# A change to a kernel

A Trainium2 kernel in raw Bass for eight cores. Each change is traced through the code before it is run; then its result is given, and at the end why.

## The inputs

From the reference program:

~~~python
kernel_name = 'mk_decoder_preln_d4_seqx_r8_377e0e'
~~~

The reference program's inputs, by name, type and shape, before any split over the cores:

~~~text
x: float32 [2, 512, 128]
ctx_1024: float32 [2, 77, 128]
mask_BxSxS2_ik1: int32 [2, 512, 77]
mask_Bx1xSxS2_ik1: int32 [2, 1, 512, 77]
mask_BxS_bf1: bool [2, 512]
L0_attn_W: float32 [384, 128]
L0_attn_b: float32 [384]
L0_xattn_gamma: float32 [128]
L0_xattn_beta: float32 [128]
L0_ffn_w1: float32 [8, 128, 128]
L0_ffn_w2: float32 [8, 128, 128]
L0_ffn_w3: float32 [8, 128, 128]
L0_ffn_ws1: float32 [128, 32]
L0_ffn_ws2: float32 [128, 32]
L0_ffn_ws3: float32 [32, 128]
L0_ffn_wr: float32 [128, 8]
L1_attn_Wq: float32 [128, 128]
L1_attn_bq: float32 [128]
L1_attn_Wk: float32 [128, 128]
L1_attn_bk: float32 [128]
L1_attn_Wv: float32 [128, 128]
L1_attn_bv: float32 [128]
L1_attn_Wo: float32 [128, 128]
L1_attn_bo: float32 [128]
L1_attn_head_gates: float32 [16]
L1_attn_rel_bias: float32 [127, 16]
L1_xattn_Wq: float32 [128, 128]
L1_xattn_bq: float32 [128]
L1_xattn_Wk: float32 [128, 128]
L1_xattn_bk: float32 [128]
L1_xattn_Wv: float32 [128, 128]
L1_xattn_bv: float32 [128]
L1_xattn_Wo: float32 [128, 128]
L1_xattn_bo: float32 [128]
L1_ffn_W1: float32 [8, 128, 512]
L1_ffn_b1: float32 [8, 512]
L1_ffn_W2: float32 [8, 512, 128]
L1_ffn_b2: float32 [8, 128]
L1_ffn_Wg: float32 [128, 8]
L1_ffn_bg: float32 [8]
L2_attn_W_hg: float32 [256, 128]
L2_xattn_attn_norm_w: float32 [2, 128]
L2_xattn_Wq: float32 [2, 128, 1024]
L2_xattn_Wk: float32 [2, 128, 1024]
L2_xattn_Wv: float32 [2, 128, 1024]
L2_xattn_Wo: float32 [2, 1024, 128]
L2_xattn_bo: float32 [2, 128]
L2_xattn_cross_norm_w: float32 [2, 128]
L2_xattn_cWq: float32 [2, 128, 1024]
L2_xattn_cWk: float32 [2, 128, 1024]
L2_xattn_cWv: float32 [2, 128, 1024]
L2_xattn_cWo: float32 [2, 1024, 128]
L2_xattn_cbo: float32 [2, 128]
L2_xattn_ff_norm_w: float32 [2, 128]
L2_xattn_ff_w1: float32 [2, 128, 512]
L2_xattn_ff_b1: float32 [2, 512]
L2_xattn_ff_w2: float32 [2, 512, 128]
L2_xattn_ff_b2: float32 [2, 128]
L2_xattn_norm_out_w: float32 [128]
L2_xattn_proj_w: float32 [128, 128]
L2_xattn_proj_b: float32 [128]
L2_ffn_w1: float32 [512, 128]
L2_ffn_b1: float32 [512]
L2_ffn_w2: float32 [128, 512]
L2_ffn_b2: float32 [128]
L3_attn_Wd: float32 [128, 128]
L3_attn_bd: float32 [128]
L3_attn_Wb: float32 [128, 16]
L3_attn_bb: float32 [16]
L3_attn_Wc: float32 [128, 16]
L3_attn_bc: float32 [16]
L3_attn_Wo: float32 [128, 128]
L3_attn_bo: float32 [128]
L3_attn_A: float32 [128, 16]
L3_xattn_Wq: float32 [128, 128]
L3_xattn_bq: float32 [128]
L3_xattn_Wk: float32 [128, 128]
L3_xattn_bk: float32 [128]
L3_xattn_Wv: float32 [128, 128]
L3_xattn_bv: float32 [128]
L3_xattn_Wo: float32 [128, 128]
L3_xattn_bo: float32 [128]
L3_ffn_w_gate: float32 [8, 128]
L3_ffn_w_in: float32 [8, 512, 128]
L3_ffn_w_out: float32 [8, 128, 512]
~~~

## The kernel

This version passes the check below. Parts that the changes do not touch are left out, as marked.

~~~python
from contextlib import ExitStack
import numpy as np
import concourse.bass as bass
from concourse import mybir
F32 = mybir.dt.float32
F32R = mybir.dt.float32r
BF16 = mybir.dt.bfloat16
I32 = mybir.dt.int32
U8 = mybir.dt.uint8
ALU = mybir.AluOpType
ACT = mybir.ActivationFunctionType
AXX = mybir.AxisListType.X
P = 128
CORES, BATCHES = 8, 2
SHARE = CORES // BATCHES
B, T, C = 1, 512, 128
NT = B * T // P
TB = T // P
KC = 77
H = 16
# ... lines 21 to 24 left out
BARS = (-(2.0 ** 111), -(2.0 ** 100), 2.0 ** 80)
# ... lines 26 to 28 left out
        self.sem = ctx.enter_context(nc.semaphore(name))
        self.base = 0
        self.count = 0
    def step(self):
        self.count += 1
        return 1
    def at(self, n):
        return self.base + n
# ... lines 37 to 40 left out
        self.sem = ctx.enter_context(nc.semaphore(name))
        self.count = 0
    def link(self, eng, ins):
        self.count += 1
        ins.then_inc(self.sem, 1)
        eng.wait_ge(self.sem, self.count)
# ... lines 47 to 50 left out
def wide(ap, n, axis):
    return ap.unsqueeze(axis).broadcast_to(list(ap.shape[:axis]) + [n] + list(ap.shape[axis:]))
# ... lines 53 to 64 left out
        self.sig = {n: Signal(nc, ctx, n) for n in self.SIGNALS}
        self.bank = [ctx.enter_context(nc.psum_tensor(f"bank{i}", [P, BANK], F32)) for i in range(8)]
        def sb(name, shape, dt=F32):
            return ctx.enter_context(nc.sbuf_tensor(name, shape, dt))
        self.x_sb = sb("x_sb", [P, NT, C])
# ... lines 70 to 72 left out
        self.xn_t = sb("xn_t", [P, B * T])
# ... lines 74 to 82 left out
    for _ in range(n):
        core.nc.tensor.matmul(bank[:], core.ident, core.warm, start=True, stop=True)
def normalise(core, src, ident, mean_free=True, weight=None, keep_rows=None, loads=(), tiles=TB, prefetch=None,
              also_pool=None):
    nc, sig = core.nc, core.sig
# ... lines 88 to 97 left out
            eng.wait_ge(sig["act_done"].sem, sig["act_done"].at(sum(t < n for t in others)))
# ... lines 99 to 146 left out
                    scale_row(nc.gpsimd, t).then_inc(sig["act_done"].sem, sig["act_done"].step())
# ... lines 148 to 168 left out
                        sig["act_done"].sem, sig["act_done"].step())
# ... lines 170 to 174 left out
def project(core, jobs, rope=None, prefetch=None, zeros=(), spread=None, idle=0):
    nc, sig = core.nc, core.sig
    NB, RING = 6, 4
# ... lines 178 to 185 left out
        elif i in by_act:
            eng.wait_ge(sig["act_done"].sem, sig["act_done"].at(by_act.index(i) + 1))
        else:
            eng.wait_ge(sig["prod_done"].sem, sig["prod_done"].at(by_dve.index(i) + 1))
    with nc.Block() as block:
# ... lines 191 to 203 left out
                        sig["raw_ready"].sem, sig["raw_ready"].step())
# ... lines 205 to 209 left out
                    sig["mm_done"].sem, sig["mm_done"].step())
# ... lines 211 to 217 left out
        def _(act):
            for i in by_act:
                dst, lhs, rhs, col, add, _ = plain[i]
                act.wait_ge(sig["mm_done"].sem, sig["mm_done"].at(i + 1))
                if zeros:
                    act.wait_ge(sig["zeroed"].sem, sig["zeroed"].at(len(zeros)))
                src = core.bank[i % NB][:lhs.shape[-1], :rhs.shape[-1]]
                nc.scalar.activation(dst, src, ACT.Identity, bias=0.0 if col is None else col).then_inc(
                    sig["act_done"].sem, sig["act_done"].step())
        @block.gpsimd
        def _(pool):
# ... lines 229 to 232 left out
            for n, i in enumerate(turned):
                dst = plain[i][0]
# ... lines 235 to 240 left out
        def _(dve):
# ... lines 242 to 244 left out
                dve.wait_ge(sig["mm_done"].sem, sig["mm_done"].at(i + 1))
# ... lines 246 to 252 left out
                dve.wait_ge(sig["raw_ready"].sem, sig["raw_ready"].at(n // 2 + 1))
# ... lines 254 to 258 left out
            def take(i):
                dst, lhs, rhs, col, add, _ = plain[i]
                dve.wait_ge(sig["mm_done"].sem, sig["mm_done"].at(i + 1))
                if zeros:
                    dve.wait_ge(sig["zeroed"].sem, sig["zeroed"].at(len(zeros)))
                src = core.bank[i % NB][:lhs.shape[-1], :rhs.shape[-1]]
                if add is not None:
                    ins = nc.vector.tensor_tensor(dst, src, add, ALU.add)
                elif col is None:
                    ins = nc.vector.tensor_copy(dst, src)
                else:
                    ins = nc.vector.tensor_scalar(dst, src, col, None, ALU.add)
                ins.then_inc(sig["prod_done"].sem, sig["prod_done"].step())
# ... lines 272 to 277 left out
            for i in range(len(plain)):
# ... lines 279 to 284 left out
                        swapped(n - 1)
                        swapped(n)
# ... lines 287 to 309 stand in the diff
                    sig["mm_done"].sem, sig["mm_done"].step())
            keep_busy(core, 3, core.bank[RING])
# ... lines 312 to 325 stand in the diff
                act.wait_ge(sig["k_taken"].sem, sig["k_taken"].at(g + 1))
                nc.scalar.activation(k_high[:, g % 2, :], k_whole[:, g % 2, :], ACT.Copy).then_inc(
                    sig["high_done"].sem, sig["high_done"].step())
        if also_pool is not None:
            @block.gpsimd
            def _(pool):
                also_pool(pool)
# ... lines 333 to 342 stand in the diff
                    dve.wait_ge(sig["high_done"].sem, sig["high_done"].at(2 * g + n + 1))
                    nc.vector.scalar_tensor_tensor(
                        out=dst[:, g, :], in0=high[:, g % 2, :].bitcast(F32), scalar=low_part[:, n:n + 1],
                        in1=src[:, g % 2, :], op0=ALU.mult, op1=ALU.add).then_inc(
# ... lines 347 to 355 left out
def causal_attention(core, ctx, q_of, k_of, v_of, dst, ident, wo, causal, prefetch=None, e_room=None, v_bias=None):
    nc, sig = core.nc, core.sig
    units = [(h, qt) for h in range(H) for qt in range(TB)]
    U = len(units)
# ... lines 360 to 367 left out
    o_t = core.xn_t
    room = core.xn[:].rearrange("p t c -> p (t c)")
    nmax, den, rden = (room[:, i * U:(i + 1) * U] for i in range(3))
    s_bank, t_bank, o_bank, y_bank = core.bank[0:4], core.bank[4:6], core.bank[6], core.bank[7]
# ... lines 372 to 375 left out
    out_at = {value_step(g) + 7: g for g in range(groups)}
# ... lines 377 to 380 left out
    with nc.Block() as block:
# ... lines 382 to 386 left out
        def _(pe):
# ... lines 388 to 396 left out
            def turn(u):
                h, qt = units[u]
                divided, done = (by_pool, sig["kept"]) if u in by_pool else (by_dve, sig["norm_rows"])
                pe.wait_ge(done.sem, done.at(divided.index(u) + 1))
                if u >= NT2:
                    pe.wait_ge(sig["turn_taken"].sem, sig["turn_taken"].at(u - NT2 + 1))
                for k in range(qt + 1):
                    ins = nc.tensor.transpose(t_bank[u % NT2][:, k * P:(k + 1) * P],
                                              e_sb[:, u % NE, k * P:(k + 1) * P], ident)
                ins.then_inc(sig["turn_done"].sem, sig["turn_done"].step())
            def values(g, k):
                if k == 0:
                    pe.wait_ge(sig["turn_taken"].sem, sig["turn_taken"].at(TB * JOINT * (g + 1)))
                    if g >= 1:
                        pe.wait_ge(sig["o_done"].sem, sig["o_done"].at(g))
                for h in range(JOINT * g, JOINT * (g + 1)):
                    row = (h * 32) % P
                    ins = nc.tensor.matmul(o_bank[row:row + 32, k * P:], v_of(h, k), e_t[:, h % NTS, k, k * P:],
                                           start=k == 0, stop=k == TB - 1)
                if k == TB - 1:
                    ins.then_inc(sig["pv_done"].sem, sig["pv_done"].step())
            def out(g):
                pe.wait_ge(sig["o_done"].sem, sig["o_done"].at(g + 1))
# ... lines 420 to 424 left out
                ins.then_inc(sig["out_done"].sem, sig["out_done"].step())
# ... lines 426 to 438 left out
                pool.wait_ge(sig["sum_turned"].sem, sig["sum_turned"].at(by_pool.index(u) + 1))
                nc.gpsimd.tensor_scalar(e, e, rden[:, u:u + 1], 1.0, ALU.mult, ALU.mult).then_inc(
                    sig["kept"].sem, sig["kept"].step())
        @block.vector
        def _(dve):
# ... lines 444 to 449 left out
            def divide(u):
                h, qt = units[u]
                dve.wait_ge(sig["exp_done"].sem, sig["exp_done"].at(u + 1))
                ins = nc.vector.reciprocal(rden[:, u:u + 1], den[:, u:u + 1])
                if u in by_pool:
                    ins.then_inc(sig["sum_turned"].sem, sig["sum_turned"].step())
                    return
                link(dve, ins)
                e = e_sb[:, u % NE, :(qt + 1) * P]
                nc.vector.tensor_scalar(e, e, rden[:, u:u + 1], None, ALU.mult).then_inc(
                    sig["norm_rows"].sem, sig["norm_rows"].step())
            def add(g):
                dve.wait_ge(sig["out_done"].sem, sig["out_done"].at(g + 1))
                if g >= 1:
                    dve.wait_ge(sig["out_added"].sem, sig["out_added"].at(g))
                rows = dst[:].rearrange("p t c -> p (t c)")
# ... lines 466 to 475 left out
        def _(act):
            def exps(u):
                h, qt = units[u]
                n = (qt + 1) * P
                act.wait_ge(sig["max_done"].sem, sig["max_done"].at(u + 1))
                if u >= NE:
                    act.wait_ge(sig["turn_done"].sem, sig["turn_done"].at(u - NE + 1))
                nc.scalar.activation(e_sb[:, u % NE, :n], s_bank[u % NS][:, :n], ACT.Exp, bias=nmax[:, u:u + 1],
                                     accum_out=den[:, u:u + 1]).then_inc(sig["exp_done"].sem, sig["exp_done"].step())
            def copy(u):
                h, qt = units[u]
                n = qt + 1
                act.wait_ge(sig["turn_done"].sem, sig["turn_done"].at(u + 1))
                if h >= NTS:
                    act.wait_ge(sig["pv_done"].sem, sig["pv_done"].at((h - NTS) // JOINT + 1))
                nc.scalar.activation(e_t[:, h % NTS, 0:n, qt * P:(qt + 1) * P],
                                     t_bank[u % NT2][:, :n * P].rearrange("p (k q) -> p k q", q=P), ACT.Copy).then_inc(
                    sig["turn_taken"].sem, sig["turn_taken"].step())
            def take(g):
                act.wait_ge(sig["pv_done"].sem, sig["pv_done"].at(g + 1))
                if g >= 1:
                    act.wait_ge(sig["out_done"].sem, sig["out_done"].at(g))
                nc.scalar.activation(o_t[:], o_bank[:], ACT.Identity, bias=v_bias[:, g:g + 1]).then_inc(
                    sig["o_done"].sem, sig["o_done"].step())
            for i in range(steps):
                if LAG <= i < U + LAG:
                    copy(i - LAG)
                if i < U:
                    exps(i)
# ... lines 505 to 511 stand in the diff
    NS, NW, NL, NET = 4, 10, 12, 8
    LATE = 7
    def sb(name, shape, dt=F32):
        return ctx.enter_context(nc.sbuf_tensor(f"{name}_{nc.next_id()}", shape, dt))
    s_sb, work, e_t = sb("t_s", [P, NW, T]), sb("t_work", [P, 2, T]), sb("t_et", [P, NET, TB, P])
    first_mask, second_mask, low_mask = (sb(n, [P, 2, T], BF16) for n in ("t_first", "t_second", "t_low"))
    unread = sb("t_unread", [P, T], BF16)
    best, least = sb("t_best", [P, NL, 32]), sb("t_least", [P, NL])
    count, whole, rest = sb("t_count", [P, U]), sb("t_whole", [P, BATCH]), sb("t_rest", [P, BATCH])
    early, fit = sb("t_early", [P, BATCH, 25]), sb("t_fit", [P, BATCH, 25])
# ... lines 522 to 528 stand in the diff
            def _(sp):
                prefetch(sp)
        @block.tensor
        def _(pe):
# ... lines 533 to 537 left out
            def scores(u):
                g, qt, j = units[u]
                rows = slice(32 * j, 32 * j + 32)
                nc.tensor.matmul(s_bank[u % NS][:], q[rows, g, qt * P:(qt + 1) * P], k[rows, g, :], start=False,
                                 stop=True).then_inc(sig["s_done"].sem, sig["s_done"].step())
            def bar_first(u):
                pe.wait_ge(sig["first_masked"].sem, sig["first_masked"].at(u + 1))
                nc.tensor.matmul(s_bank[u % NS][:], barred[0], first_mask[:, u % 2, :], start=False,
                                 stop=True, skip_group_check=True).then_inc(sig["first_barred"].sem, sig["first_barred"].step())
            def bar_second(u):
                pe.wait_ge(sig["second_masked"].sem, sig["second_masked"].at(u + 1))
                nc.tensor.matmul(s_bank[u % NS][:], barred[1], second_mask[:, u % 2, :], start=False,
                                 stop=True, skip_group_check=True).then_inc(sig["second_barred"].sem, sig["second_barred"].step())
# ... lines 551 to 556 stand in the diff
                    nc.tensor.matmul(t_bank[u % 2][:, c * P:(c + 1) * P], s_sb[:, u % NW, c * P:(c + 1) * P], ident,
                                     is_transpose=True, start=c == 0, stop=False)
                for c in range(TB):
                    ins = nc.tensor.matmul(t_bank[u % 2][:, c * P:(c + 1) * P], low_mask[:, u % 2, c * P:(c + 1) * P],
                                           barred[2], start=False, stop=c == TB - 1)
                ins.then_inc(sig["turn_done"].sem, sig["turn_done"].step())
            def values(b, c):
                g, qt = divmod(b, TB)
                if c == 0:
                    pe.wait_ge(sig["exp_done"].sem, sig["exp_done"].at(BATCH * (b + 1)))
                    if b == 0:
# ... lines 568 to 586 stand in the diff
                if 0 <= i - 2 < U:
                    bar_second(i - 2)
                if i + 1 < U:
                    place_bias(i + 1)
                    scores(i + 1)
                b, c = divmod(i - LATE - 4, BATCH)
                if 0 <= b < NB:
# ... lines 594 to 600 stand in the diff
                if i == U + 1:
# ... lines 602 to 621 stand in the diff
            listed = {}
            def first(u):
                dve.wait_ge(sig["s_taken"].sem, sig["s_taken"].at(u + 1))
                if u >= NL:
                    dve.wait_ge(sig["shifted"].sem, sig["shifted"].at(u - NL + 1))
                nc.vector.max(best[:, u % NL, 0:8], s_sb[:, u % NW, :]).then_inc(
                    sig["first_done"].sem, sig["first_done"].step())
            def second(u):
                dve.wait_ge(sig["first_barred"].sem, sig["first_barred"].at(u + 1))
                nc.vector.max(best[:, u % NL, 8:16], s_bank[u % NS][:]).then_inc(
                    sig["second_done"].sem, sig["second_done"].step())
            def third(u):
                dve.wait_ge(sig["second_barred"].sem, sig["second_barred"].at(u + 1))
                link(dve, nc.vector.max(best[:, u % NL, 16:24], s_bank[u % NS][:]))
                nc.vector.match_replace(work[:, u % 2, :], best[:, u % NL, 16:24], s_bank[u % NS][:], -3.0e38).then_inc(
# ... lines 637 to 640 left out
            def smallest(b):
                at = BATCH * b % NL
                counted = count[:, BATCH * b:BATCH * (b + 1)]
                dve.wait_ge(sig["counted"].sem, sig["counted"].at(BATCH * (b + 1)))
# ... lines 645 to 648 left out
                link(dve, nc.vector.tensor_tensor(early[:, :, 8:25], wide(rest[:], 17, 2),
                                                  wide(need[:, 8:25], BATCH, 1), ALU.is_gt))
                dve.wait_ge(core.dve_chain.sem, listed[BATCH * (b + 1) - 1])
                link(dve, nc.vector.scalar_tensor_tensor(out=fit[:], in0=early[:], scalar=-1.0e37,
# ... lines 653 to 665 stand in the diff
                if 0 <= i - 1 < U:
                    second(i - 1)
                if 0 <= i - 2 < U:
                    third(i - 2)
                if 0 <= i - 3 < U:
# ... lines 671 to 683 stand in the diff
                pool.wait_ge(sig["s_taken"].sem, sig["s_taken"].at(u + 1))
                pool.wait_ge(sig["first_done"].sem, sig["first_done"].at(u + 1))
# ... lines 686 to 697 left out
            for i in range(U + 1):
                if i < U:
# ... lines 700 to 706 stand in the diff
        def _(act):
            def take_scores(u):
                act.wait_ge(sig["s_done"].sem, sig["s_done"].at(u + 1))
                if u >= NW:
                    act.wait_ge(sig["turn_done"].sem, sig["turn_done"].at(u - NW + 1))
                nc.scalar.activation(s_sb[:, u % NW, :], s_bank[u % NS][:], ACT.Copy).then_inc(
# ... lines 713 to 718 left out
            def prepare(u):
                s = s_sb[:, u % NW, :]
                act.wait_ge(sig["least_done"].sem, sig["least_done"].at(u // BATCH + 1))
                if u >= 2:
                    act.wait_ge(sig["turn_done"].sem, sig["turn_done"].at(u - 1))
                nc.scalar.activation(low_mask[:, u % 2, :], s, ACT.Relu, bias=least[:, u % NL:u % NL + 1],
                                     scale=-1.0).then_inc(sig["low_masked"].sem, sig["low_masked"].step())
                act.wait_ge(sig["low_masked"].sem, sig["low_masked"].at(u + 1))
                nc.scalar.activation(s, s, ACT.Identity, bias=best[:, u % NL, 0:1], scale=-1.0).then_inc(
                    sig["shifted"].sem, sig["shifted"].step())
            def exps(u):
                act.wait_ge(sig["turn_done"].sem, sig["turn_done"].at(u + 1))
                if u >= NET:
# ... lines 732 to 742 stand in the diff
                    number(i - 3)
                if 0 <= i - LATE - 1 < U:
                    exps(i - LATE - 1)
                if 0 <= i - LATE < U:
# ... lines 747 to 759 stand in the diff
    PAIRS = H // 2
    units = [(p, qt, h) for p in range(PAIRS) for qt in range(TB) for h in range(2)]
    U, PER, STEPS = len(units), 2 * TB, H * TB // 2
    NS, NE, NT2, NTS = 4, 8, 2, 4
    LAG = 2
    LAST = PAIRS - 1
# ... lines 766 to 768 left out
    o_t, last_t = core.xn_t, e_sb[:, 0, :]
    room = core.xn[:].rearrange("p t c -> p (t c)")
    least, den, rden = (room[:, i * U:(i + 1) * U] for i in range(3))
    s_bank, t_bank, o_bank, y_bank = core.bank[0:4], core.bank[4:6], core.bank[6], core.bank[7]
# ... lines 773 to 775 left out
    def rows(h):
# ... lines 777 to 779 left out
    with nc.Block() as block:
        @block.tensor
        def _(pe):
# ... lines 783 to 789 left out
            def turn(u):
                pe.wait_ge(sig["norm_rows"].sem, sig["norm_rows"].at(u + 1))
                if u >= NT2:
                    pe.wait_ge(sig["turn_taken"].sem, sig["turn_taken"].at(u - NT2 + 1))
                for c in range(TB):
                    ins = nc.tensor.transpose(t_bank[u % NT2][:, c * P:(c + 1) * P],
                                              e_sb[:, u % NE, c * P:(c + 1) * P], ident)
                ins.then_inc(sig["turn_done"].sem, sig["turn_done"].step())
            def values(p, c):
                if c == 0:
                    pe.wait_ge(sig["turn_taken"].sem, sig["turn_taken"].at(PER * (p + 1)))
                    if p >= 1:
                        pe.wait_ge(sig["o_done"].sem, sig["o_done"].at(p))
                for h in range(2):
                    at = (2 * p + h) * 64
                    ins = nc.tensor.matmul(o_bank[rows(h), :], v[:, c, at:at + 64], e_t[:, (2 * p + h) % NTS, c, :],
                                           start=c == 0, stop=c == TB - 1)
                if c == TB - 1:
                    ins.then_inc(sig["pv_done"].sem, sig["pv_done"].step())
# ... lines 809 to 817 left out
                ins.then_inc(sig["pv_done"].sem, sig["pv_done"].step())
            def out(p):
                pe.wait_ge(sig["o_done"].sem, sig["o_done"].at(p + 1))
# ... lines 821 to 825 left out
                ins.then_inc(sig["out_done"].sem, sig["out_done"].step())
            def last_out(half):
                pe.wait_ge(sig["o_done"].sem, sig["o_done"].at(LAST + half + 1))
# ... lines 829 to 832 left out
                    ins.then_inc(sig["y_done"].sem, sig["y_done"].step())
# ... lines 834 to 854 left out
                pool.wait_ge(sig["sum_turned"].sem, sig["sum_turned"].at(u + 1))
# ... lines 856 to 862 left out
                    dve.wait_ge(sig["turn_done"].sem, sig["turn_done"].at(u - NE + 1))
# ... lines 864 to 867 left out
            def divide(u):
                dve.wait_ge(sig["exp_done"].sem, sig["exp_done"].at(u + 1))
                nc.vector.reciprocal(rden[:, u:u + 1], den[:, u:u + 1]).then_inc(
                    sig["sum_turned"].sem, sig["sum_turned"].step())
# ... lines 872 to 876 left out
            dve.wait_ge(sig["y_done"].sem, sig["y_done"].at(1))
# ... lines 878 to 881 left out
            def exps(u):
                act.wait_ge(sig["s_taken"].sem, sig["s_taken"].at(u + 1))
                e = e_sb[:, u % NE, :]
                nc.scalar.activation(e, e, ACT.Exp, bias=least[:, u:u + 1], scale=-1.0,
                                     accum_out=den[:, u:u + 1]).then_inc(sig["exp_done"].sem, sig["exp_done"].step())
            def copy(u):
                p, qt, h = units[u]
                act.wait_ge(sig["turn_done"].sem, sig["turn_done"].at(u + 1))
                if p >= 2:
                    act.wait_ge(sig["pv_done"].sem, sig["pv_done"].at(p - 1))
# ... lines 892 to 894 left out
            def take(p):
                act.wait_ge(sig["pv_done"].sem, sig["pv_done"].at(p + 1))
                if p >= 1:
                    act.wait_ge(sig["out_done"].sem, sig["out_done"].at(p))
                nc.scalar.activation(o_t[:], o_bank[:], ACT.Copy).then_inc(sig["o_done"].sem, sig["o_done"].step())
            def last_take(half):
                act.wait_ge(sig["pv_done"].sem, sig["pv_done"].at(LAST + half + 1))
                nc.scalar.activation(last_t[:, queries(half)], last_bank[half][:, :T // 2], ACT.Copy).then_inc(
                    sig["o_done"].sem, sig["o_done"].step())
# ... lines 904 to 917 left out
    nc, sig = core.nc, core.sig
    def sb(name, shape, dt=F32):
        return ctx.enter_context(nc.sbuf_tensor(f"{name}_{nc.next_id()}", shape, dt))
    s_bank = core.bank[0]
    t_bank = (core.bank[4], core.bank[7])
    o_bank = core.bank[5]
    e_sb = sb("ce_sb", [P, G, KC])
    s_sb = sb("cs_sb", [P, G, KC])
# ... lines 926 to 928 left out
    rden = sb("crden", [P, G])
    o_sb = sb("co_sb", [P, G * C])
# ... lines 931 to 954 left out
                    ins.then_inc(sig["turn_done"].sem, sig["turn_done"].step())
            def values(u):
                if u >= 1:
                    pe.wait_ge(sig["o_done"].sem, sig["o_done"].at(u))
                pe.wait_ge(sig["turn_taken"].sem, sig["turn_taken"].at(NQ * (u + 1)))
                for g in range(G):
                    ins = nc.tensor.matmul(o_bank[:, g * C:(g + 1) * C], e_t[:KC, g, :],
                                           v_of(units[u], g), start=True, stop=True)
                ins.then_inc(sig["pv_done"].sem, sig["pv_done"].step())
# ... lines 964 to 987 left out
                dve.wait_ge(sig["pv_done"].sem, sig["pv_done"].at(u + 1))
                nc.vector.tensor_tensor(
                    o_sb[:].rearrange("p (g d) -> p g d", d=C), o_bank[:].rearrange("p (g d) -> p g d", d=C),
                    wide(rden[:], C, 2), ALU.mult).then_inc(sig["o_done"].sem, sig["o_done"].step())
                dve.wait_ge(sig["o_done"].sem, sig["o_done"].at(u + 1))
# ... lines 993 to 1001 left out
                    act.wait_ge(sig["turn_done"].sem, sig["turn_done"].at(NQ * u))
# ... lines 1003 to 1006 left out
                    act.wait_ge(sig["turn_done"].sem, sig["turn_done"].at(n + 1))
                    if u >= 1:
                        act.wait_ge(sig["pv_done"].sem, sig["pv_done"].at(u))
# ... lines 1010 to 1019 left out
def paired_context_attention(core, ctx, batches, q_of, k_pair, v_of, hd, dst, ident, wo, bo, mask=None,
                             prefetch=None):
    nc, sig = core.nc, core.sig
    units = [(b, p) for b in batches for p in range(H // 2)]
    U = len(units)
    per_group = 1 if hd == 64 else 2
    col = 64 if hd == 64 else 32
    BL = 2 * TB
# ... lines 1028 to 1030 left out
    s_sb = sb("p_s", [P, 2, BL, KC])
# ... lines 1032 to 1034 left out
    o_t = sb("p_ot", [P, 2, T])
    mx, den, rden = sb("p_mx", [P, U, BL]), sb("p_den", [P, U, BL]), sb("p_rden", [P, U, BL])
    t_bank, o_bank, y_bank = core.bank[4:6], core.bank[6], core.bank[7]
# ... lines 1038 to 1063 left out
                    ins.then_inc(sig["turn_done"].sem, sig["turn_done"].step())
            def values(u):
                b, p = units[u]
                g = u // per_group
                pe.wait_ge(sig["turn_taken"].sem, sig["turn_taken"].at(2 * (u + 1)))
                if g >= 1 and u % per_group == 0:
                    pe.wait_ge(sig["o_done"].sem, sig["o_done"].at(g))
                for h in (2 * p, 2 * p + 1):
                    at = h * col % P
                    ins = nc.tensor.matmul(o_bank[at:at + col, :], v_of(b, h), e_t[:, u % 2, h % 2, :],
                                           start=True, stop=True)
                ins.then_inc(sig["pv_done"].sem, sig["pv_done"].step())
# ... lines 1076 to 1190 left out
            def exps(u):
                ready = sig["s_taken"] if mask is None else sig["max_done"]
                act.wait_ge(ready.sem, ready.at(u + 1))
                if u >= NE:
                    act.wait_ge(sig["turn_done"].sem, sig["turn_done"].at(2 * (u - NE + 1)))
                nc.scalar.activation(e_sb[:, u % NE], s_sb[:, u % 2], ACT.Exp).then_inc(
                    sig["exp_done"].sem, sig["exp_done"].step())
# ... lines 1198 to 1204 left out
            def take(g):
                act.wait_ge(sig["pv_done"].sem, sig["pv_done"].at((g + 1) * per_group))
                if g >= 2:
                    act.wait_ge(sig["out_done"].sem, sig["out_done"].at(g - 1))
                nc.scalar.activation(o_t[:, g % 2, :], o_bank[:], ACT.Copy).then_inc(
                    sig["o_done"].sem, sig["o_done"].step())
# ... lines 1211 to 1220 left out
def own_context_attention(core, ctx, q, keys, v, dst, ident, wo, bo):
    nc, sig = core.nc, core.sig
    GROUPS, GH = 4, H // 4
# ... lines 1224 to 1239 left out
            def values(g):
                pe.wait_ge(sig["turn_taken"].sem, sig["turn_taken"].at(g + 1))
                for h in range(g * GH, (g + 1) * GH):
                    ins = nc.tensor.matmul(o_bank[:, h * HD:(h + 1) * HD], e_t[:, h, :], v[:, h * HD:(h + 1) * HD],
                                           start=True, stop=True)
                return ins
# ... lines 1246 to 1686 left out
            def turn(t):
                if t in by_dve:
                    pe.wait_ge(sig["norm_rows"].sem, sig["norm_rows"].at(t + 1))
                else:
                    pe.wait_ge(sig["kept"].sem, sig["kept"].at(t - 1))
                nc.tensor.transpose(x_bank[t // 2][:, t % 2 * P:(t % 2 + 1) * P], centred[:, t, :], ident).then_inc(
                    sig["norm_turned"].sem, sig["norm_turned"].step())
# ... lines 1694 to 1898 left out
OWN_CONTEXT = [("wq", C), ("wk", C), ("wv", C), ("wo", C), ("bq", 1), ("bk", 1), ("bv", C)]
# ... lines 1900 to 1915 left out
RELS = 2 * T - 1
TOEPLITZ = T + (TB - 1) * P
# ... lines 1918 to 1925 left out
def decoder(nc, d):
    with ExitStack() as ctx:
# ... lines 1928 to 1947 left out
        load = {n: ctx.enter_context(nc.semaphore(f"load_{n}")) for n in (
# ... lines 1949 to 1955 left out
        LOADED = 16 * parts
# ... lines 1957 to 1959 left out
        with ExitStack() as scope:
# ... lines 1961 to 1982 left out
            def fetch_biases(sp):
                base = d["relative"]
                for h in range(H):
                    src = bass.AP(base.tensor, h * RELS, [[1, P], [1, TOEPLITZ]])
                    sp.dma_start(arena[:, h * TOEPLITZ:(h + 1) * TOEPLITZ], src).then_inc(load["toeplitz"], 16)
# ... lines 1988 to 2004 left out
            def small_self(name, prefetch=None, also_pool=None, loads=(), gates=None):
                with ExitStack() as s:
                    def tb(n, shape, dt=F32):
                        return s.enter_context(nc.sbuf_tensor(f"{n}_{nc.next_id()}", shape, dt))
# ... lines 2009 to 2018 stand in the diff
                        return slice(32 * (h % 4), 32 * (h % 4) + 32)
                    causal_attention(core, s, lambda h, qt: q[rows(h), h // 4, qt * P:(qt + 1) * P],
                                     lambda h: k[rows(h), h // 4, :], lambda h, c: v[:, c, h * 32:(h + 1) * 32],
                                     core.x_sb, ident, lambda g: w["l0_wo"][:, g * C:(g + 1) * C],
                                     (ident_bf[:], diag_bf[:]), prefetch=prefetch, e_room=arena, v_bias=w["l0_bv"])
            normalise(core, core.x_sb, ident, loads=[(load["x"], 16), (load["const"], 16)], also_pool=copy_causal,
                      prefetch=fetch_masks)
            small_self("l0", prefetch=fetch_early, also_pool=make_masks, loads=[(load["first"], 16)])
            normalise(core, core.x_sb, ident)
            with ExitStack() as s:
                m01, mneg = masks["mask0"]
                def finish(dve, u, o_sb):
# ... lines 2031 to 2048 left out
                    tiles = core.x_sb[:, u * TB:(u + 1) * TB, :]
# ... lines 2050 to 2066 left out
        def bias(h, qt):
# ... lines 2068 to 2114 left out
        with ExitStack() as inner:
            r = views(arena, ROPE, rope_slot)
            room = [inner.enter_context(nc.sbuf_tensor(n, [P, c], F32)) for n, c in
# ... lines 2118 to 2386 left out
~~~

## The check

Each version is built for the chip and then run in the instruction-level simulator with its race detector on. The run must end, and the outputs must be finite and agree with the reference within bounds. A version can fail by a data race, a semaphore race, a deadlock, NaN or inf, wrong values, a read of memory that it has not written, or a refusal by the build. The simulator fills memory that was never written with NaN and refuses most reads of bytes that still belong to an earlier tile.

## Change 1, to the kernel above

~~~diff
--- before.py
+++ after.py
@@ -287,23 +287,24 @@
                 if spread is not None and i == spread[0] + (4 if rope is not None else 0):
                     spread_out(spread[0])
     core.end_region()
-def stacked_heads(core, ctx, xt, weights, biases, low_part, scale, q, k, v, gated=None, loads=(), also_pool=None):
+def stacked_heads(core, ctx, xt, weights, biases, low_part, scale, q, k, v=None, gated=None, loads=(), also_pool=None):
     nc, sig = core.nc, core.sig
     GROUPS = H // 4
     def sb(name, dt=F32):
         return ctx.enter_context(nc.sbuf_tensor(f"{name}_{nc.next_id()}", [P, 2, T], dt))
     q_whole, k_whole, q_high, k_high = sb("q_whole"), sb("k_whole"), sb("q_high", F32R), sb("k_high", F32R)
     taken = (sig["q_taken"], sig["k_taken"], sig["v_taken"])
+    KINDS = 2 if v is None else 3
     RING = 6
     with nc.Block() as block:
         @block.tensor
         def _(pe):
             for sem, value in loads:
                 pe.wait_ge(sem, value)
-            for n in range(3 * GROUPS):
-                g, which = divmod(n, 3)
+            for n in range(KINDS * GROUPS):
+                g, which = divmod(n, KINDS)
                 if n >= RING:
-                    pe.wait_ge(taken[which].sem, taken[which].at(g - RING // 3 + 1))
+                    pe.wait_ge(taken[which].sem, taken[which].at(g - RING // KINDS + 1))
                 cols = slice(g * P, (g + 1) * P)
                 lhs, rhs = (xt[:, cols], weights[2]) if which == 2 else (weights[which][:, cols], xt)
                 nc.tensor.matmul(core.bank[n % RING][:], lhs, rhs, start=True, stop=True).then_inc(
@@ -312,14 +313,15 @@
         @block.scalar
         def _(act):
             for g in range(GROUPS):
-                act.wait_ge(sig["mm_done"].sem, sig["mm_done"].at(3 * g + 2))
+                act.wait_ge(sig["mm_done"].sem, sig["mm_done"].at(KINDS * g + 2))
                 if g >= 2:
                     act.wait_ge(sig["stacked"].sem, sig["stacked"].at(2 * (g - 1)))
-                nc.scalar.activation(k_whole[:, g % 2, :], core.bank[(3 * g + 1) % RING][:], ACT.Identity,
+                nc.scalar.activation(k_whole[:, g % 2, :], core.bank[(KINDS * g + 1) % RING][:], ACT.Identity,
                                      bias=biases[1][:, g:g + 1]).then_inc(sig["k_taken"].sem, sig["k_taken"].step())
-                act.wait_ge(sig["mm_done"].sem, sig["mm_done"].at(3 * g + 3))
-                nc.scalar.activation(v[:, g, :], core.bank[(3 * g + 2) % RING][:], ACT.Copy).then_inc(
-                    sig["v_taken"].sem, sig["v_taken"].step())
+                if v is not None:
+                    act.wait_ge(sig["mm_done"].sem, sig["mm_done"].at(KINDS * g + 3))
+                    nc.scalar.activation(v[:, g, :], core.bank[(KINDS * g + 2) % RING][:], ACT.Copy).then_inc(
+                        sig["v_taken"].sem, sig["v_taken"].step())
                 act.wait_ge(sig["q_taken"].sem, sig["q_taken"].at(g + 1))
                 nc.scalar.activation(q_high[:, g % 2, :], q_whole[:, g % 2, :], ACT.Copy).then_inc(
                     sig["high_done"].sem, sig["high_done"].step())
@@ -333,10 +335,10 @@
         @block.vector
         def _(dve):
             def whole(g):
-                dve.wait_ge(sig["mm_done"].sem, sig["mm_done"].at(3 * g + 1))
+                dve.wait_ge(sig["mm_done"].sem, sig["mm_done"].at(KINDS * g + 1))
                 if g >= 2:
                     dve.wait_ge(sig["stacked"].sem, sig["stacked"].at(2 * (g - 1)))
-                nc.vector.tensor_scalar(q_whole[:, g % 2, :], core.bank[3 * g % RING][:], biases[0][:, g:g + 1], scale,
+                nc.vector.tensor_scalar(q_whole[:, g % 2, :], core.bank[KINDS * g % RING][:], biases[0][:, g:g + 1], scale,
                                         ALU.add, ALU.mult).then_inc(sig["q_taken"].sem, sig["q_taken"].step())
             def stack(g):
                 for n, (dst, high, src) in enumerate(((q, q_high, q_whole), (k, k_high, k_whole))):
@@ -505,7 +507,7 @@
                 if i in take_at:
                     take(take_at[i])
     core.end_region()
-def top_attention(core, ctx, q, k, v, bias, dst, ident, flip, barred, need, wo, bo, v_bias, prefetch=None):
+def top_attention(core, ctx, q, k, v, v_from, bias, dst, ident, flip, barred, need, wo, bo, v_bias, prefetch=None):
     nc, sig = core.nc, core.sig
     units = [(g, qt, j) for g in range(H // 4) for qt in range(TB) for j in range(4)]
     U, BATCH, NB = len(units), 4, len(units) // 4
@@ -522,7 +524,14 @@
     o_sb, o_q, rden = sb("t_o", [P, T]), sb("t_oq", [P, TB, C]), sb("t_rden", [P, TB, 4])
     o_t = core.xn_t
     s_bank, t_bank, o_bank, y_bank = core.bank[0:4], core.bank[4:6], core.bank[6], core.bank[7]
-    STEPS = U + LATE + 6
+    LAST = BATCH * (NB - 1)
+    STEPS = U + 3
+    o_last, y_last, y_rows = s_bank[1], s_bank[2], s_bank[0]
+    v_bank = (t_bank[0], t_bank[1], o_bank, y_bank)
+    GROUPS = H // 4
+    pieces = [(g, BATCH * (g + 1), range(TB)) for g in range(GROUPS - 1)]
+    pieces += [(GROUPS - 1, NB - 1, range(TB - 1)), (GROUPS - 1, NB, range(TB - 1, TB))]
+    out_at = {LATE + 4 + 16 * (g + 1) + 1: g for g in range(GROUPS - 1)}
     with nc.Block() as block:
         if prefetch is not None:
             @block.sync
@@ -551,6 +560,8 @@
             def turn(u):
                 pe.wait_ge(sig["low_masked"].sem, sig["low_masked"].at(u + 1))
                 pe.wait_ge(sig["shifted"].sem, sig["shifted"].at(u + 1))
+                if u == 0:
+                    pe.wait_ge(sig["v_taken"].sem, sig["v_taken"].at(TB))
                 if u >= 2:
                     pe.wait_ge(sig["exp_done"].sem, sig["exp_done"].at(u - 1))
                 for c in range(TB):
@@ -568,19 +579,41 @@
                         pe.wait_ge(sig["aux_pool"].sem, sig["aux_pool"].at(1))
                     if qt == 0 and g >= 1:
                         pe.wait_ge(sig["o_done"].sem, sig["o_done"].at(g))
+                o = o_last[:, 0:P] if b == NB - 1 else o_bank[:, qt * P:(qt + 1) * P]
                 for j in range(4):
                     at = (4 * g + j) * 32
-                    ins = nc.tensor.matmul(o_bank[32 * j:32 * j + 32, qt * P:(qt + 1) * P], v[:, c, at:at + 32],
+                    ins = nc.tensor.matmul(o[32 * j:32 * j + 32, :], v[:, c, at:at + 32],
                                            e_t[:, (BATCH * b + j) % NET, c, :], start=c == 0, stop=c == TB - 1)
                 if c == TB - 1:
                     ins.then_inc(sig["pv_done"].sem, sig["pv_done"].step())
-            def turn_out(g):
-                pe.wait_ge(sig["o_done"].sem, sig["o_done"].at(g + 1))
-                if g >= 1:
-                    pe.wait_ge(sig["sum_turned"].sem, sig["sum_turned"].at(g))
-                for qt in range(TB):
+            def value_rows(c):
+                nc.tensor.matmul(v_bank[c][:], v_from[0][:, c * P:(c + 1) * P], v_from[1], start=True,
+                                 stop=True).then_inc(sig["mm_done"].sem, sig["mm_done"].step())
+            def turn_out(n):
+                g, _, tiles = pieces[n]
+                pe.wait_ge(sig["o_done"].sem, sig["o_done"].at(n + 1))
+                if n >= 1:
+                    pe.wait_ge(sig["sum_turned"].sem, sig["sum_turned"].at(n))
+                for qt in tiles:
                     ins = nc.tensor.transpose(y_bank[:, qt * P:(qt + 1) * P], o_sb[:, qt * P:(qt + 1) * P], ident)
                 ins.then_inc(sig["out_done"].sem, sig["out_done"].step())
+            def place_output_bias():
+                for qt in range(TB):
+                    y = y_last[:, 0:C] if qt == TB - 1 else y_rows[:, qt * C:(qt + 1) * C]
+                    nc.tensor.matmul(y, core.ones_row[0:1, :], bo, start=qt in (0, TB - 1), stop=False)
+            def turn_rows(n):
+                tiles = pieces[n][2]
+                pe.wait_ge(sig["sum_turned"].sem, sig["sum_turned"].at(n + 1))
+                for qt in tiles:
+                    ins = nc.tensor.transpose(s_bank[3][:, qt * P:(qt + 1) * P], o_q[:, qt, :], ident)
+                ins.then_inc(sig["raw_ready"].sem, sig["raw_ready"].step())
+            def output(n, done):
+                tiles = pieces[n][2]
+                pe.wait_ge(sig["act_done"].sem, sig["act_done"].at(done))
+                for qt in tiles:
+                    y = y_last[:, 0:C] if qt == TB - 1 else y_rows[:, qt * C:(qt + 1) * C]
+                    ins = nc.tensor.matmul(y, o_t[:, qt * P:(qt + 1) * P], wo, start=False, stop=qt >= TB - 2)
+                ins.then_inc(sig["y_done"].sem, sig["y_done"].step())
             place_bias(0)
             scores(0)
             for i in range(STEPS):
@@ -594,7 +627,9 @@
                     values(b, c)
                 if i < U:
                     bar_first(i)
-                if i < LATE:
+                if i < TB:
+                    value_rows(i)
+                elif i < LATE:
                     keep_busy(core, 1, y_bank)
                 if 0 <= i - LATE < U:
                     turn(i - LATE)
@@ -602,20 +637,22 @@
                     pe.wait_ge(sig["counted"].sem, sig["counted"].at(U - 3))
                 if i > U:
                     keep_busy(core, 1, s_bank[0])
-                g, late = divmod(i - LATE - 4 - 16, 16)
-                if late == 1 and 0 <= g < H // 4 - 1:
-                    turn_out(g)
-            turn_out(H // 4 - 1)
-            pe.wait_ge(sig["sum_turned"].sem, sig["sum_turned"].at(H // 4))
-            for qt in range(TB):
-                ins = nc.tensor.transpose(o_bank[:, qt * P:(qt + 1) * P], o_q[:, qt, :], ident)
-            ins.then_inc(sig["raw_ready"].sem, sig["raw_ready"].step())
-            pe.wait_ge(sig["act_done"].sem, sig["act_done"].at(1))
-            for qt in range(TB):
-                y = s_bank[0][:, qt * C:(qt + 1) * C]
-                nc.tensor.matmul(y, o_t[:, qt * P:(qt + 1) * P], wo, start=True, stop=False)
-                ins = nc.tensor.matmul(y, core.ones_row[0:1, :], bo, start=False, stop=True)
-            ins.then_inc(sig["y_done"].sem, sig["y_done"].step())
+                if i in out_at:
+                    turn_out(out_at[i])
+            for c in range(TB):
+                turn(LAST + c)
+                if c == 1:
+                    place_output_bias()
+                values(NB - 2, c)
+            for c in range(TB):
+                values(NB - 1, c)
+                if c == 1:
+                    turn_out(GROUPS - 1)
+            turn_rows(GROUPS - 1)
+            output(GROUPS - 1, 1)
+            turn_out(GROUPS)
+            turn_rows(GROUPS)
+            output(GROUPS, 2)
         @block.vector
         def _(dve):
             link, mark = core.dve_chain.link, core.dve_chain.mark
@@ -653,13 +690,24 @@
                                                          in1=best[:, at:at + BATCH, 7:32], op0=ALU.mult, op1=ALU.add))
                 nc.vector.tensor_reduce(least[:, at:at + BATCH], fit[:], AXX, ALU.max).then_inc(
                     sig["least_done"].sem, sig["least_done"].step())
-            def divide(g):
-                heads = y_bank[:].rearrange("p (t j d) -> p t j d", t=TB, j=4)
-                dve.wait_ge(sig["out_done"].sem, sig["out_done"].at(g + 1))
-                link(dve, nc.vector.reciprocal(rden[:], heads[:, :, :, 8]))
-                nc.vector.tensor_tensor(o_q[:, :, 32 * g:32 * g + 32].rearrange("p t (j d) -> p t j d", j=4),
-                                        heads[:, :, :, 0:8], wide(rden[:], 8, 3), ALU.mult).then_inc(
+            def divide(n):
+                g, _, tiles = pieces[n]
+                at = slice(tiles[0], tiles[-1] + 1)
+                heads = y_bank[:].rearrange("p (t j d) -> p t j d", t=TB, j=4)[:, at]
+                dve.wait_ge(sig["out_done"].sem, sig["out_done"].at(n + 1))
+                link(dve, nc.vector.reciprocal(rden[:, at], heads[:, :, :, 8]))
+                nc.vector.tensor_tensor(o_q[:, at, 32 * g:32 * g + 32].rearrange("p t (j d) -> p t j d", j=4),
+                                        heads[:, :, :, 0:8], wide(rden[:, at], 8, 3), ALU.mult).then_inc(
                     sig["sum_turned"].sem, sig["sum_turned"].step())
+            def last_rows(u):
+                s = s_sb[:, u % NW, :]
+                dve.wait_ge(sig["least_done"].sem, sig["least_done"].at(NB))
+                dve.wait_ge(sig["turn_done"].sem, sig["turn_done"].at(u - 1))
+                nc.vector.tensor_scalar(low_mask[:, u % 2, :], s, least[:, u % NL:u % NL + 1], None,
+                                        ALU.is_lt).then_inc(sig["low_masked"].sem, sig["low_masked"].step())
+                dve.wait_ge(sig["low_masked"].sem, sig["low_masked"].at(u + 1))
+                nc.vector.tensor_scalar(s, s, best[:, u % NL, 0:1], -1.0, ALU.subtract, ALU.mult).then_inc(
+                    sig["shifted"].sem, sig["shifted"].step())
             for i in range(STEPS):
                 if i < U:
                     first(i)
@@ -671,13 +719,17 @@
                     fourth(i - 3)
                     if (i - 3) % BATCH == BATCH - 1:
                         smallest((i - 3) // BATCH)
-                g, late = divmod(i - LATE - 4 - 16, 16)
-                if late == 2 and 0 <= g < H // 4 - 1:
-                    divide(g)
-            divide(H // 4 - 1)
+                if i - 1 in out_at:
+                    divide(out_at[i - 1])
+            for u in range(LAST, U):
+                last_rows(u)
+            divide(GROUPS - 1)
+            divide(GROUPS)
+            rows = dst[:].rearrange("p t c -> p (t c)")
             dve.wait_ge(sig["y_done"].sem, sig["y_done"].at(1))
-            rows = dst[:].rearrange("p t c -> p (t c)")
-            nc.vector.tensor_tensor(rows, rows, s_bank[0][:], ALU.add)
+            nc.vector.tensor_tensor(rows[:, 0:3 * C], rows[:, 0:3 * C], y_rows[:, 0:3 * C], ALU.add)
+            dve.wait_ge(sig["y_done"].sem, sig["y_done"].at(2))
+            nc.vector.tensor_tensor(rows[:, 3 * C:], rows[:, 3 * C:], y_last[:, 0:C], ALU.add)
         @block.gpsimd
         def _(pool):
             def mask_first(u):
@@ -700,7 +752,8 @@
                     mask_first(i)
                 if i >= 1:
                     mask_second(i - 1)
-                if i == 0:
+                if i == TB + 1:
+                    pool.wait_ge(sig["v_taken"].sem, sig["v_taken"].at(TB))
                     nc.gpsimd.memset(v[:].rearrange("p c (h w) -> p c h w", w=32)[:, :, :, 8], 1.0).then_inc(
                         sig["aux_pool"].sem, sig["aux_pool"].step())
         @block.scalar
@@ -732,11 +785,23 @@
                     act.wait_ge(sig["pv_done"].sem, sig["pv_done"].at(u // BATCH - 1))
                 nc.scalar.activation(e_t[:, u % NET].rearrange("p c q -> p (c q)"), t_bank[u % 2][:], ACT.Exp,
                                      scale=-1.0).then_inc(sig["exp_done"].sem, sig["exp_done"].step())
-            def take(g):
-                act.wait_ge(sig["pv_done"].sem, sig["pv_done"].at(TB * (g + 1)))
-                if g >= 1:
-                    act.wait_ge(sig["out_done"].sem, sig["out_done"].at(g))
-                nc.scalar.activation(o_sb[:], o_bank[:], ACT.Copy).then_inc(sig["o_done"].sem, sig["o_done"].step())
+            def take_values(c):
+                act.wait_ge(sig["mm_done"].sem, sig["mm_done"].at(c + 1))
+                nc.scalar.activation(v[:, c, :], v_bank[c][:], ACT.Copy).then_inc(
+                    sig["v_taken"].sem, sig["v_taken"].step())
+            def take(n):
+                _, batches, tiles = pieces[n]
+                cols = slice(tiles[0] * P, (tiles[-1] + 1) * P)
+                act.wait_ge(sig["pv_done"].sem, sig["pv_done"].at(batches))
+                if n >= 1:
+                    act.wait_ge(sig["out_done"].sem, sig["out_done"].at(n))
+                src = o_last[:, 0:P] if n == GROUPS else o_bank[:, cols]
+                nc.scalar.activation(o_sb[:, cols], src, ACT.Copy).then_inc(sig["o_done"].sem, sig["o_done"].step())
+            def take_rows(n, done):
+                cols = slice(pieces[n][2][0] * P, (pieces[n][2][-1] + 1) * P)
+                act.wait_ge(sig["raw_ready"].sem, sig["raw_ready"].at(done))
+                nc.scalar.activation(o_t[:, cols], s_bank[3][:, cols], ACT.Identity, bias=v_bias).then_inc(
+                    sig["act_done"].sem, sig["act_done"].step())
             take_scores(0)
             for i in range(STEPS):
                 if 0 <= i - 3 < U:
@@ -747,13 +812,16 @@
                     prepare(i - LATE)
                 if i + 1 < U:
                     take_scores(i + 1)
-                g, late = divmod(i - LATE - 4 - 16, 16)
-                if late == 0 and 0 <= g < H // 4 - 1:
-                    take(g)
-            take(H // 4 - 1)
-            act.wait_ge(sig["raw_ready"].sem, sig["raw_ready"].at(1))
-            nc.scalar.activation(o_t[:], o_bank[:], ACT.Identity, bias=v_bias).then_inc(
-                sig["act_done"].sem, sig["act_done"].step())
+                if i < TB:
+                    take_values(i)
+                if i + 1 in out_at:
+                    take(out_at[i + 1])
+            for u in range(LAST - 1, U):
+                exps(u)
+            take(GROUPS - 1)
+            take_rows(GROUPS - 1, 1)
+            take(GROUPS)
+            take_rows(GROUPS, 2)
     core.end_region()
 def paired_self_attention(core, ctx, q, k, v, scale, key_add, dst, ident, wo, bo, loads=()):
     nc, sig = core.nc, core.sig
@@ -2009,10 +2077,11 @@
                     q, k, v = tb("q8", [P, 4, T], F32R), tb("k8", [P, 4, T], F32R), tb("v8", [P, TB, 512])
                     with ExitStack() as s2:
                         stacked_heads(core, s2, core.xn_t[:, :T], [w[f"{name}_w{n}"] for n in "qkv"],
-                                      [w[f"{name}_b{n}"] for n in "qk"], w["low_part"], 8 ** -0.5, q, k, v,
+                                      [w[f"{name}_b{n}"] for n in "qk"], w["low_part"], 8 ** -0.5, q, k,
+                                      None if name == "l1" else v,
                                       None if gates is None else (w[f"{name}_wo"], gates), loads, also_pool)
                     if name == "l1":
-                        top_attention(core, s, q, k, v, bias, core.x_sb, ident, w["flip"], [m[:] for m in barred],
+                        top_attention(core, s, q, k, v, (core.xn_t[:, :T], w["l1_wv"]), bias, core.x_sb, ident, w["flip"], [m[:] for m in barred],
                                       w["need"], w["l1_wo"], row["l1_bo"], w["l1_bv"], prefetch=prefetch)
                         return
                     def rows(h):
~~~

### Trace

1. Hunks in order.
- `stacked_heads`: `v=None`, `KINDS` is 2 or 3. It touches banks 0 to 5, `mm_done` and the `*_taken` counts.
- `top_attention`: gains `v_from`, `LAST`, `STEPS = U + 3`, `pieces`, `out_at`, `v_bank`, `o_last`, `y_last` and `y_rows`.
- PE: `value_rows`, a `v_taken` wait in `turn(0)`, piecewise `turn_out`, `place_output_bias`, `turn_rows`, `output`, and an unrolled tail.
- DVE: piecewise `divide`, `last_rows` for four units, and a split final add.
- Pool: the memset of v moves to i = 5 and waits on `v_taken`.
- ACT: `take_values`, piecewise `take`, `take_rows`, and an exps tail.
- Call site: passes None for l1, plus `xn_t` and `l1_wv`.

2. Does the ring hold with KINDS = 2? There are 8 matmuls. n = 6 gives g = 3, which = 0, bank 0, and waits `q_taken.at(3 - 3 + 1)` = 1. Bank 0 was last used by n = 0, whose reader is the first q. n = 7 uses bank 1 and waits k_taken 1. ACT waits `2g + 2` for k and DVE waits `2g + 1` for q. The indices agree. `weights[2]` is not evaluated when which < 2.

3. Trip counts: U = 64, NB = 16, LAST = 60, so i runs 0..66. In the loop PE turns units 0..59 and runs values for batches 0..13 (i = 66: 55 = 13*4 + 3). ACT's loop prepares 0..59 and exps 0..58, then its tail exps 59..63. DVE's `last_rows` covers 60..63. PE's tail turns 60..63 and runs batches 14 and 15. Every unit is covered once. `out_at` = {28: 0, 44: 1, 60: 2}, the old places.

4. Is v written before use? `value_rows(0..3)` write banks 4, 5, 6 and 7, and ACT copies each after `mm_done.at(c+1)`. Pool's memset waits v_taken 4, and `values(0,0)` waits `aux_pool`. `turn(0)` waits v_taken 4 before it reuses bank 4. Those reuses are ordered.

5. At i = 4..6, `keep_busy(core, 1, y_bank)` writes bank 7. Could `take_values(3)` still be reading it? ACT's i = 3 runs `take_scores(4)` and then `take_values(3)`. `bar_first(4)` depends on s_taken 5, which comes too early to order the copy. PE's i = 4 also runs `place_bias(5)` first, whose waits are left out. The printed `counted.at(U - 3)` = 61 before rewriting `s_bank[0]`, last used by unit 60, suggests `number(u)` reads the score bank. If so, `place_bias(5)` would need counted 2. That comes from `number(1)` at ACT's i = 4, behind `take_values(3)` on a strict FIFO queue. This suspicion stays weak, since the lines are unseen.

6. Who increments `low_masked` and `shifted` now? ACT does so for units 0..59 in `prepare`, DVE for 60..63 in `last_rows`. Is ACT's sixtieth increment ordered before DVE's first?
- DVE's `last_rows(60)` waits `least_done.at(16)` and `turn_done.at(59)`.
- least_done 16 comes from `smallest(15)`, which waits `counted.at(64)`. ACT's i = 66 runs `number(63)`, then `exps(58)`, then `prepare(59)`. So counted 64 can arrive before `prepare(59)` has started.
- turn_done 59 is `turn(58)`, which needed low_masked 59 and shifted 59, i.e. units 0..58. `exps(58)` waits that same turn_done 59, and `prepare(59)` is queued behind it.
- Other DVE waits: `first(63)` needs shifted 52, `third(63)` needs second_barred 64, `divide(2)` ran at i = 61. None covers unit 59.
Nothing orders the two.

7. Follow the values. low_masked stands at 59. DVE may write `low_mask[:, 0]` for unit 60 and raise it to 60. PE's `turn(59)` waits `low_masked.at(60)`, which either engine's increment meets, and it then wants `low_mask[:, 1]`. ACT's own `low_masked.at(60)` inside `prepare(59)` is likewise met by DVE's increment while ACT's write is in flight. DVE waits 61 before its shift, which forces both low_masked increments. Its increment of `shifted` can still precede ACT's sixtieth and meet `shifted.at(60)` in `turn(59)`. Slot 9 of `s_sb` could then be transposed while ACT rewrites it. One wait can be met by different increments, and a data race lies behind it.

8. Are the DVE substitutes legal and equal otherwise? `is_lt` gives 1 where Relu(least - s) was positive. Times 2^80 under Exp with scale -1, a barred entry should still vanish. (s - best) * -1 equals best - s. The inputs are in SBUF with [P, 1] scalars. `low_mask` slot 0 was last read by `turn(58)`, covered by turn_done 59. Values are fine.

9. Tail for deadlock. `turn(60)` waits exp_done 59, and `turn(61)` waits 60, from `exps(59)` at the head of ACT's tail. `exps(60)` waits pv_done 14, and batch 13 ended in the loop. `values(15, 0)` waits exp_done 64. `turn_out(3)` waits o_done 4: `take(3)` needs pv_done 15 and out_done 3, both earlier. `take_rows(3, 1)` needs raw_ready 1, which follows `divide(3)`. `turn_out(4)` waits o_done 5 from `take(4)`, with pv_done 16 and out_done 4. No cycle.

10. PSUM in the tail. `place_output_bias` starts bank 0 at qt = 0 and bank 2 at qt = 3. Columns 1 and 2 of bank 0 find cleared bits and overwrite, as the Trainium skill's PSUM page describes for groups sharing a bank. It follows `turn(61)`, whose inputs come after least_done 16, hence after all counts; score readers are done. `o_last` is bank 1, and `turn_rows` uses bank 3. DVE's first add reads bank 0 while PE's `output(4)` writes bank 2, so there is no collision. `o_q` and `rden` slices are disjoint by tile.

11. Weighing. The bank 7 refill rests on unseen waits and probably closes. The handover of `low_masked` and `shifted` from ACT to DVE at unit 60 has no ordering edge in the printed lines, and the `.at(60)` waits in `turn(59)` and `prepare(59)` can be met by either engine. Counts, values and the deadlock check are otherwise sound. The forecast is a semaphore race reported on `low_masked` or `shifted`, with a data race as the nearest alternative.

Verdict before the run: it fails with a semaphore race (chance of passing: 17 in 100).

### Result

The version failed with a semaphore race.

~~~text
SemaphoreRace: Activation (I-5939) waits for semaphore $139 low_masked >= 60, which can be met by Activation (I-5937) (incremented it to 60) and also by DVE (I-4667) (incremented it to 61): on hardware the wait may pass after either.
~~~

## Trying a fix

Steps 6 and 7 found it: ACT's wait for 60 in `prepare(59)` can be met by its own increment of `low_masked` or by DVE's, numbered 61, from `last_rows(60)`. DVE must first wait for shifted 60, ACT's last step of unit 59, which also closes the handover of `shifted`.

~~~diff
--- before.py
+++ after.py
@@ -704,4 +704,5 @@
                 dve.wait_ge(sig["least_done"].sem, sig["least_done"].at(NB))
                 dve.wait_ge(sig["turn_done"].sem, sig["turn_done"].at(u - 1))
+                dve.wait_ge(sig["shifted"].sem, sig["shifted"].at(u))
                 nc.vector.tensor_scalar(low_mask[:, u % 2, :], s, least[:, u % NL:u % NL + 1], None,
                                         ALU.is_lt).then_inc(sig["low_masked"].sem, sig["low_masked"].step())
~~~

Shifted 60 follows ACT's wait for low_masked 60, so DVE's increments of both semaphores come after the counts that `prepare(59)` and `turn(59)` need. No cycle arises: `prepare(59)` needs only least_done 15 and turn_done 58, and later units wait for DVE's own count. The remaining risk is a second fault behind the first, such as the bank 7 refill in step 5, whose order rests on unprinted waits. That risk is modest. Chance of passing: 82 in 100.

The patched version passed the check.

The pass confirms the cure: DVE's first increments now follow ACT's sixtieth ones (not run on a chip). It gives up the overlap of `last_rows(60)` with `prepare(59)`. Two phrases need correcting. "ACT's last step of unit 59": `exps(59)` follows. "needs only least_done 15 and turn_done 58": `prepare(59)` also waits for low_masked 60 and queues behind `exps(58)`, which waits for turn_done 59. `last_rows(60)` needs that count anyway, so no cycle arises.

## Why change 1 failed

The deciding rule is the check's: where each increment is 1, as here, an increment that a wait does not count has to be ordered after that wait, or after the increments that it does count. Before the change `prepare` on ACT alone raised both semaphores for all 64 units, so one queue kept the counts in order.

A chip would be exposed too (not run): `turn(59)` could transpose its slot of `s_sb` while ACT is still rewriting it.

The trace in hindsight. The forecast was right. Step 6 decided it, by finding that neither `least_done.at(16)` nor `turn_done.at(59)` covers unit 59. Step 7 named the very wait reported, inside `prepare(59)`. Step 1 is incomplete on banks: `stacked_heads` also writes bank 6, through `keep_busy(core, 3, core.bank[RING])`, which played no part in the failure. Step 5 rested on left-out lines, the waits in `place_bias` and the body of `number`. The patched version keeps those lines, and its pass settles that doubt for the simulator only. The same pass supports steps 8 to 10 on values, deadlock and banks. The data race that step 7 put behind the semaphore race was not reported separately. In the patched version DVE raises neither count until ACT's `shifted` increment for unit 59 has come, so `turn(59)` cannot pass early.

To carry over. When a change moves the last trips of a loop from one engine to another and keeps the same counting semaphore, check, for each wait on a count that the old engine raises, that the new engine's first increment is ordered after that wait or after the increments that the wait counts. Ordering it after the old engine's final increment is enough, and so is a separate semaphore for each engine.
